# A change to a kernel

A Trainium2 kernel in raw Bass. Each change is traced through the code before it is run; then its result is given, and at the end why.

## The inputs

From the reference program:

~~~python
kernel_name = 'mk_macaron_d2_jaxref_r8_c91a48'
~~~

The reference program's inputs, by name, type and shape:

~~~text
L0_attn_x: float32 [2, 1024, 256]
L0_attn_w_qkv: float32 [6144, 256]
L0_attn_w_out: float32 [256, 2048]
L0_ffn_w_gate_up: float32 [2048, 256]
L0_ffn_w_proj: float32 [256, 1024]
L1_attn_W_Q: float32 [256, 256]
L1_attn_W_K: float32 [256, 256]
L1_attn_W_V: float32 [256, 256]
L1_ffn_gate_w: float32 [8, 256]
L1_ffn_gate_b: float32 [8]
L1_ffn_W1: float32 [8, 128, 256]
L1_ffn_W2: float32 [8, 256, 128]
L1_ffn_W3: float32 [8, 128, 256]
L1_ffn_Ws1: float32 [128, 256]
L1_ffn_Ws2: float32 [256, 128]
L1_ffn_Ws3: float32 [128, 256]
~~~

## The kernel

This version passes the check below. Parts that the changes do not touch are left out, as marked.

~~~python
import math
from collections import namedtuple
import numpy as np
import concourse.bass as bass
from concourse import mybir
from concourse.alu_op_type import AluOpType as ALU
B, S, D = 2, 1024, 256
P = 128
TT = S // P
DC = D // P
HALF = 512
NHALF = S // HALF
TPH = HALF // P
HEADS, HD = 16, 128
PAIRS = HEADS // 2
# ... lines 16 to 18 left out
NE, EI = 8, 128
# ... lines 20 to 24 left out
def shape_tables():
# ... lines 26 to 31 left out
    rope = np.stack([np.cos(ang), np.sin(ang) * sign], 1).astype(f)
    half = D // 2
# ... lines 34 to 50 left out
class Signal:
    def __init__(self, sem, stages, per_pair, per_head, first):
        self.sem, self.stages, self.per_pair, self.per_head, self.first = sem, stages, per_pair, per_head, first
    def at(self, b, n):
        done = 0
        for count, chunk in self.stages:
            if 0 < n <= count:
                return done + ((n - 1) // chunk * B + b) * chunk + (n - 1) % chunk + 1
            done, n = done + B * count, n - count
# ... lines 60 to 62 left out
    def in_pair(self, p, i):
        return self.first + p * self.per_pair + i
    def in_head(self, n, i):
        return n * self.per_head + i
def build_program(nc, x, w_qkv, w_out, w_gu, w_proj, W_Q, W_K, W_V, gate_w, gate_b, W1, W2, W3, Ws1, Ws2, Ws3,
                  t_rope, t_xpos, t_decay, t_small, t_ident, t_ones, out):
    f32, f32r, bf16, fp16 = mybir.dt.float32, mybir.dt.float32r, mybir.dt.bfloat16, mybir.dt.float16
# ... lines 70 to 72 left out
    base = -(-nc.sbuf_base // 32) * 32
    place = {"at": base}
    size_of = {f32: 4, f32r: 4, bf16: 2, fp16: 2}
    def sb(name, shape, dt):
        n = size_of[dt]
        for s in shape[1:]:
            n *= s
        t = nc.alloc_sbuf_tensor_at(name, list(shape), dt, offset=place["at"])
        place["at"] += -(-n // 32) * 32
        return t
# ... lines 83 to 184 left out
    xpos = sb("xpos", [P, 4, DC, S], f32)
    decay = sb("decay", [P, S], f32)
# ... lines 187 to 197 left out
    top_norm = place["at"]
    place["at"] = phase0
    PT_hi = sb("PT_hi", [P, 2, TT, HALF], fp16)
# ... lines 201 to 210 stand in the diff
    oT_hi = sb("oT_hi", [P, 2, D], f32r)
# ... lines 212 to 220 stand in the diff
    nbias = sb("nbias", [P, 16], f32)
    rsum = sb("rsum", [P, 16], f32)
    rinv = sb("rinv", [P, 16], f32)
    a_raw = sb("a_raw", [P, 3, 2, D], f32)
    o_raw = sb("o_raw", [P, DC, 2 * HD], f32)
    rope = sb("rope", [P, 2, S], f32)
# ... lines 227 to 246 left out
    SLOTS = 2 * TT
    BLOCKS = SLOTS // 4
    PV_LAG = 7
    P_EXP = 15
    QKO = [2, 3, 0, 1]
# ... lines 252 to 325 stand in the diff
        return body != "first"
    from contextlib import ExitStack
    ctx = ExitStack()
    with ctx:
        def signal(name, per_b=0, per_pair=0, stages=1, per_head=0, first=0):
            parts = [(per_b // stages, per_b // stages)] * stages if isinstance(per_b, int) else per_b
            return Signal(ctx.enter_context(nc.semaphore(name)), parts, per_pair, per_head, first)
        two_banks = [ctx.enter_context(nc.psum_tensor(f"banks{i}", [P, 2 * HALF], f32)) for i in range(4)]
        bank = [two_banks[i // 2][:, (i % 2) * HALF:(i % 2 + 1) * HALF] for i in range(8)]
# ... lines 335 to 380 left out
        rope_shift = signal("rope_shift", 0, 2 * 8)
        qk_psum, rope_cos_done, rope_b, rope_sum, qk_hi, qk_lo = (
            signal(n, 0, 8) for n in ("qk_psum", "rope_cos_done", "rope_b", "rope_sum", "qk_hi", "qk_lo"))
# ... lines 384 to 396 stand in the diff
        N_WP = FT // 2
        N_SETUP_ACT, N_SETUP_V = 1 + N_GU + N_WP // 2, N_WP // 2
        DOWN_BANK = [4, 5, 4, 5, 4, 5]
# ... lines 400 to 408 left out
        def weights_after(half_down, b):
            e = WEIGHTS_AFTER.get(half_down)
            return e if e and (e < NX or b < B - 1) else None
        DOWN_WITHIN = {after: DOWNS[u][1] for u, after in zip(UPS, UPS[1:])
                       if len(DOWNS.get(u, [])) == 2 and WEIGHTS_AFTER.get(DOWNS[u][0]) != after[0]}
# ... lines 414 to 423 left out
        def _(sp):
# ... lines 425 to 439 left out
            def load_expert(q):
# ... lines 441 to 443 left out
                to = moe_raw[:, q % 2]
# ... lines 445 to 455 left out
            for m in range(3):
                sp.dma_start(w_all[m][:], w_all_v[m]).then_inc(w_all_in[m].sem, 16)
            sp.dma_start(X[:, 1], x[1].rearrange("(t p) d -> p t d", p=P)).then_inc(x_in[1].sem, 16)
            sp.wait_ge(w_squared.sem, 3)
            sp.wait_ge(setup_copied.sem, N_SETUP_ACT)
            sp.wait_ge(setup_copied_v.sem, N_SETUP_V)
            sp.dma_start(rope[:], t_rope).then_inc(rope_in.sem, 16)
# ... lines 463 to 465 left out
            for i in range(3):
                sp.wait_ge(w_psum.sem, w_psum.in_head(0, i + 1))
                load_qkv(1, W_ORDER[i])
            for p in range(NP):
                n = p // B
                for z in range(SLOTS):
                    block, cols = z // 4, slice(z % 4 * P, (z % 4 + 1) * P)
                    if z % 4 == 0 and (p or block >= 2):
# ... lines 474 to 489 stand in the diff
                load_expert(q)
            sp.wait_ge(x_added.sem, x_added.before(0, 3))
            for m, w in enumerate((W_Q, W_K, W_V)):
                sp.dma_start(r_raw[:, m], w.rearrange("(c p) o -> p c o", p=P)).then_inc(ret_in.sem, 16)
            for q in range(4, 2 * B * NX):
                load_expert(q)
                if q < 8:
                    sp.dma_start(xpos[:, q - 4], t_xpos[:, q - 4]).then_inc(tables_in.sem, 16)
                if q == 8:
                    sp.dma_start(decay[:], t_decay).then_inc(tables_in.sem, 16)
            for b in range(B):
                dst = out.rearrange("b (h t p) d -> b h p t d", p=P, h=NHALF)[b:b + 1]
                for half in range(NHALF):
                    sp.wait_ge(x_added.sem, x_added.at(b, x_final(NLN, (half + 1) * TPH - 1)))
                    sp.dma_start(dst[:, half].rearrange("a p t d -> p (a t) d"),
                                 X[:, b, half * TPH:(half + 1) * TPH, :]).then_inc(x_out.sem, 16)
            sp.wait_ge(x_out.sem, B * NHALF * 16)
        @block.gpsimd
        def _(pool):
# ... lines 509 to 515 left out
            def ffn(b, f, l):
                def sum_squares(s):
# ... lines 518 to 522 left out
                    nc.gpsimd.tensor_tensor(sq_sum[:, half, ht % 2, :], sq_sum[:, half, (ht - 1) % 2, :], ff_sq[:, s % 2, :],
                                            ALU.add).then_inc(sq_added.sem, 1)
# ... lines 525 to 541 left out
            def rope_sine(j, c, order=QKO):
                half = order[j % 4] % 2
# ... lines 544 to 553 stand in the diff
                pool.wait_ge(qk_hi.sem, c(qk_hi, j + 1))
                nc.gpsimd.tensor_tensor(QK_lo[:, r, k // 2, cols], rp_q[:, j % 2, :], QK_hi[:, r, k // 2, cols],
                                        ALU.subtract).then_inc(qk_lo.sem, 1)
            def attention_pair(body, base):
                def of(sig, i, d=0):
# ... lines 559 to 583 stand in the diff
                def pre(sig, i):
                    return sig.in_pair(0, i)
                for j in range(4):
# ... lines 587 to 599 stand in the diff
                rsqrt_ln(b, l, 1)
                for i, (e, half) in enumerate(UPS):
                    if (e, half) == (NX - 1, 1) and (b, l) in following:
                        rsqrt_ln(*following[b, l], 0)
# ... lines 604 to 606 left out
                    nc.gpsimd.tensor_tensor(mT_lo[:, slot, cols], mo_h[:, i % 2, :], fl(mT_hi[:, slot, cols]),
                                            ALU.subtract).then_inc(mo_lo_done.sem, 1)
            def retention(b, l):
                rsqrt_ln(b, l, 1)
                for k, (m, oc, half) in enumerate(RET_QK):
                    pool.wait_ge(r_qhi.sem, r_qhi.at(b, k + 1))
                    cols = slice(half * HALF, (half + 1) * HALF)
                    nc.gpsimd.tensor_tensor(rq_lo[:, m, oc, cols], ra_[:, k % 2, :], fl(rq_hi[:, m, oc, cols]),
                                            ALU.subtract).then_inc(r_qlo.sem, 1)
                for i, (nh, mt, c0) in enumerate(RET_STEPS):
# ... lines 617 to 621 left out
                    nc.gpsimd.tensor_tensor(at_lo[:, mt, c0:], ra_[:, 0, c0:], fl(at_hi[:, mt, c0:]),
                                            ALU.subtract).then_inc(r_atlo[0].sem, 1)
# ... lines 624 to 635 left out
        def _(act):
            copy = ACT.Copy
# ... lines 638 to 645 left out
            def ln_hi_part(b, l, half, c, src):
                act.wait_ge(xT_psum.sem, xT_psum.at(b, l * LN_GROUPS + half * DC + c + 1))
                to = x16[:, b, c, half, 0, :] if l in LN_FP16 else xT_hi[:, c, half * HALF:(half + 1) * HALF]
# ... lines 649 to 668 left out
            def ffn(b, f, l):
# ... lines 670 to 678 left out
                def square(s):
# ... lines 680 to 682 left out
                    to = ff_sq[:, s % 2, :] if ht else sq_sum[:, half, 0, :]
# ... lines 684 to 703 left out
            def weights_hi(m, src, ready):
                act.wait_ge(w_psum.sem, ready)
# ... lines 706 to 714 stand in the diff
                nc.scalar.activation(rp_s[64:128, j % 2, :], src[0:64, :], copy).then_inc(rope_shift.sem, 1)
            def rope_hi(j, summed, order=QKO):
                r, k = j // 4, order[j % 4]
                act.wait_ge(rope_sum.sem, summed)
                nc.scalar.activation(QK_hi[:, r, k // 2, k % 2 * HALF:(k % 2 + 1) * HALF], rp_q[:, j % 2, :],
                                     copy).then_inc(qk_hi.sem, 1)
            def attention_pair(body, base):
                def of(sig, i, d=0):
                    return sig.in_pair(base + d, i)
                def of_head(sig, i, d=0):
# ... lines 725 to 738 stand in the diff
                    if z >= 4:
# ... lines 740 to 746 stand in the diff
                        act.wait_ge(op_psum.sem, of(op_psum, 2 * w, d))
                    elif has_before(body):
                        act.wait_ge(op_psum.sem, of(op_psum, 8, d - 1))
                    nc.scalar.activation(O_hi[:], bank[4 + w % 2], copy).then_inc(o_hi_done.sem, 1)
                def side_work(side):
                    src = bank[side.bank]
                    if side.name == "qk":
                        act.wait_ge(rope_b.sem, of(rope_b, side.i - 1, side.d))
                        rope_shift_step(side.i, src, of(qk_psum, side.i + 1, side.d))
# ... lines 756 to 762 stand in the diff
                    elif side.name == "wo":
# ... lines 764 to 799 stand in the diff
            def expert_weights_hi(q):
                act.wait_ge(mo_wT.sem, 2 * q + 1)
                nc.scalar.activation(w13_hi[q % LAG][:].rearrange("p a c i -> p (a c i)"), bank[6], copy).then_inc(mo_whi.sem, 1)
                act.wait_ge(mo_wT.sem, 2 * q + 2)
                nc.scalar.activation(w2_hi[q % LAG][:], bank[7][:, 0:D], copy).then_inc(mo_whi.sem, 1)
            def experts(b, m, l):
                def silu_hi(e, half):
# ... lines 807 to 813 left out
                    nc.scalar.activation(mT_hi[:, (q0 + e) % LAG, half * HALF:(half + 1) * HALF], mo_h[:, i % 2, :],
                                         copy).then_inc(mo_hi_done.sem, 1)
                def logits_copy(half):
                    act.wait_ge(lgT_psum.sem, lgT_psum.at(b, m * NHALF + half + 1))
                    nc.scalar.activation(lgT[:, half * HALF:(half + 1) * HALF], bank[4 + half][0:NE, :], copy).then_inc(lgT_copied.sem, 1)
# ... lines 819 to 845 left out
            def retention_weights_rotated(part):
                act.wait_ge(r_lo_done.sem, 2)
                of, to = ((r_hi, r_rot_hi), (r_lo, r_rot_lo))[part]
                for m in range(2):
                    src = fl(of[:, m]).rearrange("p c (i two) -> p c i two", two=2)
# ... lines 851 to 893 left out
        def _(dve):
# ... lines 895 to 899 left out
            def ln_variance(b, l, half):
                step = [(NHALF * l + half) * N_LN_STEPS]
                tiles = slice(half * TPH, (half + 1) * TPH)
                def done(ins):
                    step[0] += 1
                    ins.then_inc(ln_step.sem, 1)
                def joined():
                    dve.wait_ge(ln_step.sem, ln_step.at(b, step[0]))
                mean_e, m2_e, mean_o, m2_o = (stats[:, b, tiles, i] for i in (1, 2, 4, 5))
                mean_, dev_, ve_ = (x[:, b, tiles] for x in (mean, dev, ve))
                dve.wait_ge(ln_stats.sem, ln_stats.at(b, l * TT + (half + 1) * TPH))
                done(nc.vector.tensor_tensor(mean_, mean_e, mean_o, ALU.add))
                done(nc.vector.tensor_tensor(dev_, mean_e, mean_o, ALU.subtract))
                done(nc.vector.tensor_tensor(ve_, m2_e, m2_o, ALU.add))
                joined()
                done(nc.vector.tensor_scalar(mean_, mean_, 0.5, None, ALU.mult))
                done(nc.vector.scalar_tensor_tensor(dev_, dev_, 0.25, dev_, ALU.mult, ALU.mult))
                done(nc.vector.tensor_scalar(ve_, ve_, 1.0 / D, LN_EPS, ALU.mult, ALU.add))
                joined()
                nc.vector.tensor_tensor(ve_, ve_, dev_, ALU.add).then_inc(ln_var.sem, 1)
# ... lines 920 to 924 left out
            def ln_lo_part(b, l, half, c, src):
                dve.wait_ge(xT_hi_done.sem, xT_hi_done.at(b, l * LN_GROUPS + half * DC + c + 1))
                cols = slice(half * HALF, (half + 1) * HALF)
                to, of = ((x16[:, b, c, half, 1, :], x16[:, b, c, half, 0, :]) if l in LN_FP16 else
# ... lines 929 to 1006 left out
            def ffn(b, f, l):
# ... lines 1008 to 1025 left out
                def add(t):
# ... lines 1027 to 1076 left out
                down(1)
            def weights_lo(m, src, ready):
                dve.wait_ge(w_hi_done.sem, ready)
# ... lines 1080 to 1094 stand in the diff
                def of_head(sig, i, d=0):
                    return sig.in_head((base + d) // B, i)
                def maximum(z):
                    dve.wait_ge(s_ready.sem, of(s_ready, z + 1))
                    nc.vector.tensor_reduce(nmax[:, z:z + 1], two_banks[z % 2][:], AX, ALU.max, negate=True).then_inc(max_done.sem, 1)
# ... lines 1100 to 1108 stand in the diff
                def out_lo(w, d):
                    dve.wait_ge(o_hi_done.sem, of(o_hi_done, w + 1, d))
                    nc.vector.tensor_tensor(O_lo[:], bank[4 + w % 2], fl(O_hi[:]), ALU.subtract).then_inc(o_lo_done.sem, 1)
# ... lines 1112 to 1123 stand in the diff
                    elif side.name == "wo":
                        dve.wait_ge(wo_hi_done.sem, of_head(wo_hi_done, 1))
                        nc.vector.scalar_tensor_tensor(oT_lo[:].rearrange("p r d -> p (r d)"), src, w_back[:, 2:3],
                                                       fl(oT_hi[:].rearrange("p r d -> p (r d)")), ALU.mult,
                                                       ALU.subtract).then_inc(wo_lo_done.sem, 1)
                def add_head(side):
                    dve.wait_ge(op_psum.sem, of(op_psum, side.i + 1, side.d))
                    dve.wait_ge(rinv_done.sem, of(rinv_done, side.i // 2 + 1, side.d))
                    for j in range(2):
                        q = 2 * side.i + j
                        t = q % TT
                        of_x = (base + side.d) % B
                        nc.vector.scalar_tensor_tensor(X[:, of_x, t, :], bank[side.bank][:, j * D:(j + 1) * D], rinv[:, q:q + 1],
                                                       X[:, of_x, t, :], ALU.mult, ALU.add).then_inc(x_added.sem, 1)
                        if body in ("last", "tail") and side.d < 0 and q >= TT:
                            ln_statistics(of_x, 2, t)
                for s in range(SLOTS if has_slots(body) else TAIL):
                    if has_slots(body):
# ... lines 1142 to 1153 stand in the diff
                        if s == 1 and has_before(body):
                            sum_inverse(BLOCKS - 1, -1)
                        if s > 1 and has_slots(body):
                            sum_inverse(s // 4 - 1, 0)
                    for side in SIDES[body][s]:
                        if side.name == "op":
# ... lines 1160 to 1176 stand in the diff
                    dve.wait_ge(qk_hi.sem, pre(qk_hi, j + 1))
                    nc.vector.tensor_tensor(QK_lo[part], rp_q[:, j % 2, :], QK_hi[part], ALU.subtract).then_inc(qk_lo.sem, 1)
# ... lines 1179 to 1201 stand in the diff
            def router_best(b, m):
                step = [m * N_ROUTER]
                def done(ins):
# ... lines 1205 to 1211 left out
                bias = gb[:].unsqueeze(1).broadcast_to([P, TT, NE])
                ranks = rank.unsqueeze(1).broadcast_to([P, TT, NE])
                dve.wait_ge(mo_logits.sem, mo_logits.at(b, m + 1))
                done(nc.vector.tensor_copy(LG, bank[4][:, 0:TT * NE].rearrange("p (t e) -> p t e", t=TT)))
                done(nc.vector.tensor_reduce(mx[:], LG, AX, ALU.max))
                done(nc.vector.tensor_tensor(shifted, LG, wide(mx), ALU.subtract))
# ... lines 1218 to 1227 left out
            def router_second(b, m):
                step = [m * N_ROUTER + 12]
                def done(ins):
# ... lines 1231 to 1237 left out
                bias = gb[:].unsqueeze(1).broadcast_to([P, TT, NE])
# ... lines 1239 to 1248 left out
            def experts(b, m, l):
# ... lines 1250 to 1258 left out
                def add(e, half):
# ... lines 1260 to 1300 left out
            def retention(b, l):
# ... lines 1302 to 1330 left out
                def add(t):
# ... lines 1332 to 1382 left out
        def _(pe):
            nc.disable_value_cache = False
            def split3(to, hi, lo, rhs_hi, rhs_lo, first, last):
                nc.tensor.matmul(to, hi, rhs_hi, start=first, stop=False)
                nc.tensor.matmul(to, hi, rhs_lo, start=False, stop=False)
                return nc.tensor.matmul(to, lo, rhs_hi, start=False, stop=last)
# ... lines 1389 to 1404 left out
            for i, (c, r0) in enumerate(SETUP_GU):
# ... lines 1406 to 1411 left out
                for j in range(4):
                    src = q_out[:, (r0 + j) * 4 + 2 * c:(r0 + j) * 4 + 2 * c + 2, :].rearrange("p g k -> p (g k)")
# ... lines 1414 to 1416 left out
            for i in range(N_WP):
                pe.wait_ge(setup_copied.sem, 1 + N_GU - N_WP + i + 1)
                for j in range(4):
                    ht, r = 2 * i + j // 2, j % 2
                    g0 = NG_GU + r * (FF // GROUP) + ht * 2
                    src = q_out[:, g0:g0 + 2, :].rearrange("p g k -> p (g k)")
# ... lines 1423 to 1426 left out
            def ffn(b, f, l):
# ... lines 1428 to 1433 left out
                def up(s):
# ... lines 1435 to 1439 left out
                    for o, sig in ((0, gate_ready), (FF, up_ready)):
                        to = bank[2 * (s % 2) + (o > 0)]
# ... lines 1442 to 1447 left out
                def down(half):
# ... lines 1449 to 1454 left out
                    for t in range(half * TPH, (half + 1) * TPH):
# ... lines 1456 to 1460 left out
                        to = bank[banks[t]]
# ... lines 1462 to 1514 left out
            def attention_pair(body, base):
                def of(sig, i, d=0):
                    return sig.in_pair(base + d, i)
                def of_head(sig, i, d=0):
                    return sig.in_head((base + d) // B, i)
                def scores_of(z):
# ... lines 1521 to 1525 left out
                    elif has_before(body):
                        pe.wait_ge(exp_done.sem, of(exp_done, z - 1 + SLOTS, -1))
                    for half in range(NHALF):
                        if body == "first" and z < 2 and half == 0:
                            continue
                        cols = slice(half * HALF, (half + 1) * HALF)
                        last = split3(two_banks[z % 2][:, cols], QK_hi[:, r, 0, q], QK_lo[:, r, 0, q],
                                      QK_hi[:, r, 1, cols], QK_lo[:, r, 1, cols], True, True)
                    last.then_inc(s_ready.sem, 1)
                def times_v(part, d):
                    w, quarter = part // 4, part % 4
                    hw = slice(w // 2 * HD, (w // 2 + 1) * HD)
                    if quarter == 0:
                        if w >= 2:
                            pe.wait_ge(o_lo_done.sem, of(o_lo_done, w - 1, d))
                        elif has_before(body):
                            pe.wait_ge(o_lo_done.sem, of(o_lo_done, w - 1 + BLOCKS, d - 1))
                        for i in range(4):
                            pe.wait_ge(pt_in[i].sem, of(pt_in[i], 32 * (w + 1), d))
# ... lines 1545 to 1551 stand in the diff
                    name, d, i = after
# ... lines 1553 to 1559 stand in the diff
                        pe.wait_ge(w_lo_done.sem, of_head(w_lo_done, W_ORDER.index(i) + 1, d))
                    elif name == "ln":
# ... lines 1562 to 1565 left out
                def side_work(side):
                    to, d, i = bank[side.bank], side.d, side.i
                    bank_free(side.after)
                    if side.name == "qk":
                        pe.wait_ge(w_lo_done.sem, of_head(w_lo_done, W_ORDER.index(QKO[i % 4] // 2) + 1, d))
                        if body == "first" and d:
                            x_ready(1, 1, QKO[i % 4] % 2)
                        project((base + d) % B, i, to)
                    elif side.name == "v":
                        pe.wait_ge(w_lo_done.sem, of_head(w_lo_done, 3, d))
                        values((base + d) % B, i, to)
# ... lines 1577 to 1606 left out
            def attention():
                def pre(sig, i):
                    return sig.in_pair(0, i)
# ... lines 1610 to 1621 left out
                pe.wait_ge(qk_lo.sem, pre(qk_lo, 2))
                for z in range(2):
# ... lines 1624 to 1630 stand in the diff
            def expert_weights(q):
                pe.wait_ge(moe_in[q % 2].sem, 48 * (q // 2 + 1))
# ... lines 1633 to 1814 left out
~~~

## The check

Each version is built for the chip and then run in the instruction-level simulator with its race detector on. The run must end, and the outputs must be finite and agree with the reference within bounds. A version can fail by a data race, a semaphore race, a deadlock, NaN or inf, wrong values, a read of memory that it has not written, or a refusal by the build. The simulator fills memory that was never written with NaN and refuses most reads of bytes that still belong to an earlier tile. The race detector takes semaphore waits and drains, with what follows from them, as order. Queue order serves between TensorE's matmuls and transposes, except in the row-tile case below; on another engine it does not order a compute instruction's write after an earlier compute instruction's read, whatever the distance. It also counts as data races, when nothing orders them, two engines on one PSUM bank and 32-partition quadrant, reads included; two matmuls from different row tiles of one tiling mode into one bank and quadrant; and two Pool instructions in which different Q7 cores both read or both write the same 16 partitions, the cores being counted from each operand's start partition. A wait on an engine's compute instruction covers its earlier compute instructions. Most reads of SBUF or PSUM bytes last written under another tensor's name are refused, padding included.

## Change 1, to the kernel above

~~~diff
--- before.py
+++ after.py
@@ -201,10 +201,11 @@
     PT_lo = sb("PT_lo", [P, 2, TT, HALF], fp16)
     QK_hi = sb("QK_hi", [P, 2, 2, S], fp16)
     QK_lo = sb("QK_lo", [P, 2, 2, S], fp16)
-    V_hi = sb("V_hi", [P, TT, 2 * HD], fp16)
-    V_lo = sb("V_lo", [P, TT, 2 * HD], fp16)
+    V_hi = sb("V_hi", [P, 2, TT, 2 * HD], fp16)
+    V_lo = sb("V_lo", [P, 2, TT, 2 * HD], fp16)
     Ph = sb("Ph", [P, 4, S], fp16)
     Pl = sb("Pl", [P, 4, S], fp16)
+    rp_q = sb("rp_q", [P, 2, HALF], f32)
     place["at"] = max(place["at"], top_ffn)
     aT_hi = sb("aT_hi", [P, 3, DC, 2 * HD], fp16)
     aT_lo = sb("aT_lo", [P, 3, DC, 2 * HD], fp16)
@@ -212,9 +213,7 @@
     oT_lo = sb("oT_lo", [P, 2, D], f32r)
     O_hi = sb("O_hi", [P, HALF], f32r)
     O_lo = sb("O_lo", [P, HALF], f32r)
-    rp_a = sb("rp_a", [P, 2, HALF], f32)
-    rp_q = sb("rp_q", [P, 2, HALF], f32)
-    Pm = sb("Pm", [P, 2, S], f32)
+    Pm = sb("Pm", [P, 3, S], f32)
     rp_s = sb("rp_s", [P, 2, HALF], f32)
     rp_b = sb("rp_b", [P, 2, HALF], f32)
     nmax = sb("nmax", [P, 16], f32)
@@ -252,74 +251,75 @@
     PRE_QKO = [2, 0, 3, 1]
     QK_READY = {0: 3, 4: 4, 8: 7, 12: 8}
     W_ORDER = [1, 0, 2]
-    LO_POOL = (3, 5, 6, 7, 8, 13)
     Side = namedtuple("Side", "name d i bank after")
     op0, op1, op2, op3, op4, op5, op6, op7 = (("op", -1, k) for k in range(8))
     always = {
-        0: [Side("qk", 0, 4, 6, ("qk", 0, 3)), Side(*op1, 7, op0)],
-        1: [Side("qk", 0, 5, 7, op1)],
-        2: [],
-        3: [Side("v", 0, 0, 7, ("qk", 0, 5)), Side(*op2, 6, ("qk", 0, 4))],
-        4: [Side("qk", 0, 6, 6, op2), Side(*op3, 7, ("v", 0, 0))],
-        5: [Side("v", 0, 1, 7, op3)],
-        6: [Side("qk", 0, 7, 6, ("qk", 0, 6))],
-        7: [Side("v", 0, 2, 7, ("v", 0, 1)), Side(*op4, 6, ("qk", 0, 7))],
-        8: [Side("v", 0, 3, 6, op4), Side(*op5, 7, ("v", 0, 2))],
-        9: [Side("qk", 1, 0, 7, op5)],
-        10: [],
-        11: [Side("qk", 1, 1, 7, ("qk", 1, 0)), Side(*op6, 6, ("v", 0, 3))],
-        12: [Side("qk", 1, 2, 6, op6), Side(*op7, 7, ("qk", 1, 1))],
-        14: [Side("qk", 1, 3, 6, ("qk", 1, 2))]}
+        0: [Side("qk", 0, 5, 6, ("qk", 0, 4)), Side(*op2, 7, ("v", 0, 1))],
+        1: [],
+        2: [Side("qk", 0, 6, 6, ("qk", 0, 5)), Side(*op3, 7, op2)],
+        3: [Side("v", 0, 2, 7, op3)],
+        4: [Side("qk", 0, 7, 6, ("qk", 0, 6)), Side(*op4, 7, ("v", 0, 2))],
+        5: [Side("v", 0, 3, 7, op4)],
+        6: [Side("qk", 1, 0, 6, ("qk", 0, 7)), Side(*op5, 7, ("v", 0, 3))],
+        7: [],
+        8: [Side("qk", 1, 1, 6, ("qk", 1, 0)), Side(*op6, 7, op5)],
+        9: [],
+        10: [Side("qk", 1, 2, 6, ("qk", 1, 1)), Side(*op7, 7, op6)],
+        11: [],
+        12: [Side("qk", 1, 3, 6, ("qk", 1, 2)), Side("op", 0, 0, 7, op7)],
+        13: [Side("v", 1, 0, 7, ("op", 0, 0))],
+        14: [Side("qk", 1, 4, 6, ("qk", 1, 3)), Side("op", 0, 1, 7, ("v", 1, 0))],
+        15: [Side("v", 1, 1, 7, ("op", 0, 1))]}
     SIDES = {}
     SIDES["even"] = {**always,
-        13: [Side("wo", 0, 0, 7, op7)],
-        15: [Side("op", 0, 0, 7, ("wo", 0, 0))]}
+        11: [Side("wo", 0, 0, 7, op7)],
+        12: [Side("qk", 1, 3, 6, ("qk", 1, 2)), Side("op", 0, 0, 7, ("wo", 0, 0))]}
     SIDES["odd"] = {**always,
-        2: [Side("w", 1, 1, 6, ("qk", 0, 4))],
-        3: [Side("v", 0, 0, 7, ("qk", 0, 5)), Side(*op2, 6, ("w", 1, 1))],
-        10: [Side("w", 1, 0, 6, ("v", 0, 3))],
-        11: [Side("qk", 1, 1, 7, ("qk", 1, 0)), Side(*op6, 6, ("w", 1, 0))],
-        13: [Side("w", 1, 2, 7, op7)],
-        15: [Side("op", 0, 0, 7, ("w", 1, 2))]}
+        1: [Side("w", 1, 1, 7, op2)],
+        2: [Side("qk", 0, 6, 6, ("qk", 0, 5)), Side(*op3, 7, ("w", 1, 1))],
+        7: [Side("w", 1, 0, 7, op5)],
+        8: [Side("qk", 1, 1, 6, ("qk", 1, 0)), Side(*op6, 7, ("w", 1, 0))],
+        9: [Side("w", 1, 2, 7, op6)],
+        10: [Side("qk", 1, 2, 6, ("qk", 1, 1)), Side(*op7, 7, ("w", 1, 2))]}
     SIDES["first"] = {
         0: [Side("qk", 0, 4, 6, ("v", 0, 1))],
         1: [Side("qk", 0, 5, 7, ("v", 0, 0))],
-        2: [Side("ln", 1, 0, 6, ("qk", 0, 4))],
-        3: [Side("ln", 1, 1, 7, ("qk", 0, 5))],
-        4: [Side("qk", 0, 6, 6, ("ln", 1, 0))],
-        5: [Side("ln", 1, 2, 7, ("ln", 1, 1))],
-        6: [Side("qk", 0, 7, 6, ("qk", 0, 6))],
-        7: [Side("v", 0, 2, 7, ("ln", 1, 2))],
-        8: [Side("v", 0, 3, 6, ("qk", 0, 7)), Side("ln", 1, 3, 7, ("v", 0, 2))],
-        9: [Side("qk", 1, 0, 7, ("ln", 1, 3))],
-        10: [],
-        11: [Side("qk", 1, 1, 7, ("qk", 1, 0))],
-        12: [Side("qk", 1, 2, 6, ("v", 0, 3))],
-        13: [Side("wo", 0, 0, 7, ("qk", 1, 1))],
-        14: [Side("qk", 1, 3, 6, ("qk", 1, 2))],
-        15: [Side("op", 0, 0, 7, ("wo", 0, 0))]}
+        2: [Side("qk", 0, 6, 6, ("qk", 0, 4))],
+        3: [Side("ln", 1, 0, 7, ("qk", 0, 5))],
+        4: [Side("qk", 0, 7, 6, ("qk", 0, 6))],
+        5: [Side("ln", 1, 1, 7, ("ln", 1, 0))],
+        6: [Side("ln", 1, 2, 6, ("qk", 0, 7))],
+        7: [Side("v", 0, 2, 7, ("ln", 1, 1))],
+        8: [Side("qk", 1, 0, 6, ("ln", 1, 2)), Side("v", 0, 3, 7, ("v", 0, 2))],
+        9: [Side("ln", 1, 3, 7, ("v", 0, 3))],
+        10: [Side("qk", 1, 1, 6, ("qk", 1, 0)), Side("v", 1, 0, 7, ("ln", 1, 3))],
+        11: [Side("wo", 0, 0, 7, ("v", 1, 0))],
+        12: [Side("qk", 1, 2, 6, ("qk", 1, 1)), Side("op", 0, 0, 7, ("wo", 0, 0))],
+        13: [Side("v", 1, 1, 7, ("op", 0, 0))],
+        14: [Side("qk", 1, 3, 6, ("qk", 1, 2)), Side("op", 0, 1, 7, ("v", 1, 1))],
+        15: [Side("qk", 1, 4, 7, ("op", 0, 1))]}
+    SIDES["second"] = {**SIDES["odd"],
+        0: [Side("qk", 0, 5, 6, ("qk", 0, 3)), Side(*op2, 7, ("qk", 0, 4))]}
     SIDES["last"] = {**{s: [side for side in sides if side.d < 1] for s, sides in always.items()},
-        11: [Side(*op6, 6, ("v", 0, 3))],
-        12: [Side(*op7, 7, op5)],
-        13: [Side("ln", 1, 0, 7, op7)],
-        14: [Side("ln", 1, 1, 6, op6)],
-        15: [Side("op", 0, 0, 7, ("ln", 1, 0))]}
+        11: [Side("ln", 1, 0, 7, op7)],
+        12: [Side("op", 0, 0, 7, ("ln", 1, 0))],
+        13: [Side("ln", 1, 1, 7, ("op", 0, 0))],
+        14: [Side("op", 0, 1, 7, ("ln", 1, 1))]}
     SIDES["tail"] = {s: [] for s in range(SLOTS)}
     SIDES["tail"].update({
-        0: [Side(*op1, 6, ("ln", 0, 1))],
-        2: [Side(*op2, 7, op0)], 3: [Side(*op3, 6, op1)],
-        4: [Side(*op4, 7, op2)], 5: [Side(*op5, 6, op3)],
-        8: [Side(*op6, 7, op4)], 9: [Side(*op7, 6, op5)]})
+        0: [Side(*op2, 6, ("qk", -1, 7))], 1: [Side(*op3, 7, op1)],
+        4: [Side(*op4, 6, op2)], 5: [Side(*op5, 7, op3)],
+        8: [Side(*op6, 6, op4)], 9: [Side(*op7, 7, op5)]})
     TAIL = 10
     LN_SIDE = {"first": (1, 1), "last": (0, 2), "tail": (0, 2)}
     NP = B * PAIRS
     def block_done(s, body):
-        if body == "tail":
-            return {1: (1, -1), 4: (2, -1), 7: (3, -1)}.get(s)
-        done = {13: (0, 0), 1: (1, -1), 5: (2, -1), 9: (3, -1)}.get(s)
-        return done if done and (body != "first" or done[1] == 0) else None
+        done = {11: (0, 0), 15: (1, 0), 3: (2, -1), 7: (3, -1)}.get(s)
+        return done if done and (body != "first" or done[1] == 0) and (body != "tail" or done[1] < 0) else None
     def pv_part(s):
         return (s - PV_LAG, 0) if s >= PV_LAG else (s - PV_LAG + SLOTS, -1)
+    def body_of(p):
+        return {0: "first", 1: "second", NP - 1: "last", NP: "tail"}.get(p, "odd" if p % B else "even")
     def has_slots(body):
         return body != "tail"
     def has_before(body):
@@ -384,13 +384,11 @@
         v_psum, v_hi_done, v_lo_done = (signal(n, 0, 4) for n in ("v_psum", "v_hi_done", "v_lo_done"))
         s_ready, max_done, bias_done, exp_done, ph_done = (
             signal(n, 0, SLOTS) for n in ("s_ready", "max_done", "bias_done", "exp_done", "ph_done"))
-        pl_done, pl_done_pool = signal("pl_done", 0, SLOTS - len(LO_POOL)), signal("pl_done_pool", 0, len(LO_POOL))
+        pl_done = signal("pl_done", 0, SLOTS)
         pt_in = [signal(f"pt_in{i}", 0, 2 * 16 * BLOCKS) for i in range(4)]
         pv_done, rinv_done = signal("pv_done", 0, 4 * BLOCKS), signal("rinv_done", 0, BLOCKS)
         o_hi_done, o_lo_done = signal("o_hi_done", 0, BLOCKS), signal("o_lo_done", 0, BLOCKS)
         op_psum = signal("op_psum", 0, 8)
-        def lo_before(z, pooled):
-            return sum((k in LO_POOL) == pooled for k in range(z + 1))
         SETUP_GU = [(c, r0) for r0 in range(0, 2 * FT, 4) for c in range(DC)]
         SETUP_BANK = [0, 1, 3, 4]
         N_GU = len(SETUP_GU)
@@ -474,16 +472,13 @@
                         sp.wait_ge(pv_done.sem, pv_done.in_pair(p, 4 * (block - 1)))
                     sp.wait_ge(ph_done.sem, ph_done.in_pair(p, z + 1))
                     sp.dma_start_transpose(out=PT_hi[:, block % 2, :, cols], in_=Ph[:, z % 4, :]).then_inc(pt_in[z % 4].sem, 16)
-                    if z in LO_POOL:
-                        sp.wait_ge(pl_done_pool.sem, pl_done_pool.in_pair(p, lo_before(z, True)))
-                    else:
-                        sp.wait_ge(pl_done.sem, pl_done.in_pair(p, lo_before(z, False)))
+                    sp.wait_ge(pl_done.sem, pl_done.in_pair(p, z + 1))
                     sp.dma_start_transpose(out=PT_lo[:, block % 2, :, cols], in_=Pl[:, z % 4, :]).then_inc(pt_in[z % 4].sem, 16)
-                    if p % B and z in (5, 11, 14) and n + 2 < PAIRS:
-                        i = (5, 11, 14).index(z)
+                    if p % B and z in (3, 9, 11) and n + 2 < PAIRS:
+                        i = (3, 9, 11).index(z)
                         sp.wait_ge(w_psum.sem, w_psum.in_head(n + 1, i + 1))
                         load_qkv(n + 2, W_ORDER[i])
-                    if p % B == 0 and z == 14 and n + 1 < PAIRS:
+                    if p % B == 0 and z == 13 and n + 1 < PAIRS:
                         sp.wait_ge(wo_psum.sem, wo_psum.in_head(n, 1))
                         load_wo(n + 1)
             for q in (2, 3):
@@ -544,10 +539,6 @@
                 pool.wait_ge(rope_shift.sem, c(rope_shift, 2 * (j + 1)))
                 nc.gpsimd.tensor_tensor(rp_b[:, j % 2, :], rp_s[:, j % 2, :], rope[:, 1, half * HALF:(half + 1) * HALF],
                                         ALU.mult).then_inc(rope_b.sem, 1)
-            def rope_add(j, c):
-                pool.wait_ge(rope_b.sem, c(rope_b, j + 1))
-                pool.wait_ge(rope_cos_done.sem, c(rope_cos_done, j + 1))
-                nc.gpsimd.tensor_tensor(rp_q[:, j % 2, :], rp_a[:, j % 2, :], rp_b[:, j % 2, :], ALU.add).then_inc(rope_sum.sem, 1)
             def rope_lo(j, c):
                 r, k = j // 4, QKO[j % 4]
                 cols = slice(k % 2 * HALF, (k % 2 + 1) * HALF)
@@ -559,25 +550,32 @@
                     return sig.in_pair(base + d, i)
                 def of_head(sig, i, d=0):
                     return sig.in_head((base + d) // B, i)
-                for s in range(SLOTS):
-                    for side in SIDES[body].get(s - 1, []):
-                        if side.name == "qk":
+                def probs_lo(z, d):
+                    k = ((base + d) * SLOTS + z) % 3
+                    pool.wait_ge(ph_done.sem, of(ph_done, z + 1, d))
+                    nc.gpsimd.tensor_tensor(Pl[:, z % 4, :], Pm[:, k, :], Ph[:, z % 4, :], ALU.subtract).then_inc(pl_done.sem, 1)
+                def sides_of(s):
+                    if s >= 0:
+                        return [side for side in SIDES[body][s] if side.name == "qk"]
+                    if has_before(body):
+                        return [side._replace(d=side.d - 1) for side in SIDES[body_of(base - 1)][s + SLOTS] if side.name == "qk"]
+                    return []
+                for s in range(SLOTS if has_slots(body) else 1):
+                    if has_slots(body):
+                        for side in sides_of(s - 1):
                             c = (lambda sig, i, d=side.d: of(sig, i, d))
                             pool.wait_ge(rope_sum.sem, c(rope_sum, side.i - 1))
                             rope_sine(side.i, c)
-                            pool.wait_ge(qk_lo.sem, c(qk_lo, side.i - 1))
-                            rope_add(side.i, c)
-                    z = s - 1
-                    if z in LO_POOL:
-                        pool.wait_ge(ph_done.sem, of(ph_done, z + 1))
-                        nc.gpsimd.tensor_tensor(Pl[:, z % 4, :], Pm[:, z % 2, :], Ph[:, z % 4, :],
-                                                ALU.subtract).then_inc(pl_done_pool.sem, 1)
-                    for side in SIDES[body].get(s - 2, []):
-                        if side.name == "qk":
+                    if s:
+                        probs_lo(s - 1, 0)
+                    elif has_before(body):
+                        probs_lo(SLOTS - 1, -1)
+                    if has_slots(body):
+                        if s == 0 and body == "first":
+                            rope_lo(3, of)
+                        for side in sides_of(s - 3):
                             rope_lo(side.i, lambda sig, i, d=side.d: of(sig, i, d))
-                    if s == 0:
-                        rope_lo(3, of)
-                    if body == "last" and s == 10:
+                    if body == "last" and s == 8:
                         rsqrt_ln(0, 2, 0)
             def attention():
                 pool.wait_ge(rope_in.sem, 16)
@@ -587,13 +585,11 @@
                     if j >= 2:
                         pool.wait_ge(rope_sum.sem, pre(rope_sum, j - 1))
                     rope_sine(j, pre, PRE_QKO)
-                pool.wait_ge(rope_sum.sem, pre(rope_sum, 3))
-                pool.wait_ge(qk_lo.sem, pre(qk_lo, 2))
-                rope_add(3, pre)
                 for half in range(NHALF):
                     rsqrt_ln(1, 1, half)
                 attention_pair("first", 0)
-                for p in range(1, NP - 1):
+                attention_pair("second", 1)
+                for p in range(2, NP - 1):
                     attention_pair("odd" if p % B else "even", p)
                 attention_pair("last", NP - 1)
             def experts(b, m, l):
@@ -706,9 +702,9 @@
                 act.wait_ge(w_scales.sem, N_SCALES)
                 nc.scalar.activation(aT_hi[:, m].rearrange("p c o -> p (c o)"), src, copy,
                                      scale=w_inv[:, m:m + 1]).then_inc(w_hi_done.sem, 1)
-            def values_hi(i, src, ready):
+            def values_hi(k, i, src, ready):
                 act.wait_ge(v_psum.sem, ready)
-                nc.scalar.activation(V_hi[:, 2 * i:2 * i + 2, :].rearrange("p t o -> p (t o)"), src, copy).then_inc(v_hi_done.sem, 1)
+                nc.scalar.activation(V_hi[:, k, 2 * i:2 * i + 2, :].rearrange("p t o -> p (t o)"), src, copy).then_inc(v_hi_done.sem, 1)
             def rope_shift_step(j, src, ready):
                 act.wait_ge(qk_psum.sem, ready)
                 nc.scalar.activation(rp_s[0:64, j % 2, :], src[64:128, :], copy).then_inc(rope_shift.sem, 1)
@@ -725,14 +721,12 @@
                     return sig.in_head((base + d) // B, i)
                 def exponentials(z):
                     act.wait_ge(bias_done.sem, of(bias_done, z + 1))
-                    if z >= 2:
-                        if z - 2 in LO_POOL:
-                            act.wait_ge(pl_done_pool.sem, of(pl_done_pool, lo_before(z - 2, True)))
-                        else:
-                            act.wait_ge(pl_done.sem, of(pl_done, lo_before(z - 2, False)))
+                    k = (base * SLOTS + z) % 3
+                    if z >= 3:
+                        act.wait_ge(pl_done.sem, of(pl_done, z - 2))
                     elif has_before(body):
-                        act.wait_ge(pl_done.sem, of(pl_done, lo_before(z - 2 + SLOTS, False), -1))
-                    nc.scalar.activation(Pm[:, z % 2, :], two_banks[z % 2][:], ACT.Exp, bias=nbias[:, z:z + 1],
+                        act.wait_ge(pl_done.sem, of(pl_done, z - 2 + SLOTS, -1))
+                    nc.scalar.activation(Pm[:, k, :], two_banks[z % 2][:], ACT.Exp, bias=nbias[:, z:z + 1],
                                          scale=s_scale[:], accum_out=rsum[:, z:z + 1]).then_inc(exp_done.sem, 1)
                 def probs_hi(z):
                     act.wait_ge(exp_done.sem, of(exp_done, z + 1))
@@ -740,7 +734,7 @@
                         act.wait_ge(pt_in[z % 4].sem, of(pt_in[z % 4], 32 * (z // 4)))
                     elif has_before(body):
                         act.wait_ge(pt_in[z % 4].sem, of(pt_in[z % 4], 32 * BLOCKS, -1))
-                    nc.scalar.activation(Ph[:, z % 4, :], Pm[:, z % 2, :], copy).then_inc(ph_done.sem, 1)
+                    nc.scalar.activation(Ph[:, z % 4, :], Pm[:, (base * SLOTS + z) % 3, :], copy).then_inc(ph_done.sem, 1)
                 def out_hi(w, d):
                     act.wait_ge(pv_done.sem, of(pv_done, 4 * w + 4, d))
                     if w:
@@ -756,7 +750,7 @@
                     elif side.name == "w":
                         weights_hi(side.i, src, of_head(w_psum, W_ORDER.index(side.i) + 1, side.d))
                     elif side.name == "v":
-                        values_hi(side.i, src, of(v_psum, side.i + 1, side.d))
+                        values_hi((base + side.d) % 2, side.i, src, of(v_psum, side.i + 1, side.d))
                     elif side.name == "ln":
                         of_x, l = LN_SIDE[body]
                         ln_hi_part(of_x, l, side.i // DC, side.i % DC, src)
@@ -764,36 +758,42 @@
                         act.wait_ge(wo_psum.sem, of_head(wo_psum, 1))
                         nc.scalar.activation(oT_hi[:].rearrange("p r d -> p (r d)"), src, copy,
                                              scale=w_back[:, 2:3]).then_inc(wo_hi_done.sem, 1)
+                def sides_of(s):
+                    if s >= 0:
+                        return [side for side in SIDES[body][s] if side.name == "qk"]
+                    if has_before(body):
+                        return [side._replace(d=side.d - 1) for side in SIDES[body_of(base - 1)][s + SLOTS] if side.name == "qk"]
+                    return []
                 for s in range(SLOTS if has_slots(body) else TAIL):
                     if block_done(s, body):
                         out_hi(*block_done(s, body))
                     if has_slots(body):
                         exponentials(s)
-                    for side in SIDES[body].get(s - 2, []):
-                        if side.name == "qk":
-                            rope_hi(side.i, of(rope_sum, side.i + 1, side.d))
-                    if s == 0 and has_slots(body):
-                        rope_hi(3, of(rope_sum, 4))
-                    if has_slots(body):
-                        probs_hi(s)
                     for side in SIDES[body][s]:
                         side_work(side)
+                    if has_slots(body):
+                        if s == 0 and body == "first":
+                            rope_hi(3, of(rope_sum, 4))
+                        for side in sides_of(s - 2):
+                            rope_hi(side.i, of(rope_sum, side.i + 1, side.d))
+                        probs_hi(s)
             def attention():
                 def pre(sig, i):
                     return sig.in_pair(0, i)
                 rope_shift_step(0, bank[3], pre(qk_psum, 1))
                 rope_shift_step(1, bank[0], pre(qk_psum, 2))
-                values_hi(0, bank[7], pre(v_psum, 1))
+                values_hi(0, 0, bank[7], pre(v_psum, 1))
                 rope_hi(0, pre(rope_sum, 1), PRE_QKO)
                 rope_hi(1, pre(rope_sum, 2), PRE_QKO)
-                values_hi(1, bank[6], pre(v_psum, 2))
+                values_hi(0, 1, bank[6], pre(v_psum, 2))
                 act.wait_ge(rope_b.sem, pre(rope_b, 1))
                 rope_shift_step(2, bank[4], pre(qk_psum, 3))
                 act.wait_ge(rope_b.sem, pre(rope_b, 2))
                 rope_shift_step(3, bank[5], pre(qk_psum, 4))
                 rope_hi(2, pre(rope_sum, 3), PRE_QKO)
                 attention_pair("first", 0)
-                for p in range(1, NP - 1):
+                attention_pair("second", 1)
+                for p in range(2, NP - 1):
                     attention_pair("odd" if p % B else "even", p)
                 attention_pair("last", NP - 1)
                 attention_pair("tail", NP)
@@ -1080,15 +1080,18 @@
                 nc.vector.scalar_tensor_tensor(aT_lo[:, m].rearrange("p c o -> p (c o)"), src, w_inv[:, m:m + 1],
                                                aT_hi[:, m].rearrange("p c o -> p (c o)"), ALU.mult,
                                                ALU.subtract).then_inc(w_lo_done.sem, 1)
-            def values_lo(i, src, ready):
+            def values_lo(k, i, src, ready):
                 dve.wait_ge(v_hi_done.sem, ready)
-                to, of = (x[:, 2 * i:2 * i + 2, :].rearrange("p t o -> p (t o)") for x in (V_lo, V_hi))
+                to, of = (x[:, k, 2 * i:2 * i + 2, :].rearrange("p t o -> p (t o)") for x in (V_lo, V_hi))
                 nc.vector.tensor_tensor(to, src, of, ALU.subtract).then_inc(v_lo_done.sem, 1)
             def rope_cos(j, src, shifted, order=QKO):
                 half = order[j % 4] % 2
                 dve.wait_ge(rope_shift.sem, shifted)
-                nc.vector.tensor_tensor(rp_a[:, j % 2, :], src, rope[:, 0, half * HALF:(half + 1) * HALF],
-                                        ALU.mult).then_inc(rope_cos_done.sem, 1)
+                nc.vector.tensor_tensor(src, src, rope[:, 0, half * HALF:(half + 1) * HALF], ALU.mult).then_inc(rope_cos_done.sem, 1)
+            def rope_add(j, src, c):
+                dve.wait_ge(rope_cos_done.sem, c(rope_cos_done, j + 1))
+                dve.wait_ge(rope_b.sem, c(rope_b, j + 1))
+                nc.vector.tensor_tensor(rp_q[:, j % 2, :], src, rp_b[:, j % 2, :], ALU.add).then_inc(rope_sum.sem, 1)
             def attention_pair(body, base):
                 def of(sig, i, d=0):
                     return sig.in_pair(base + d, i)
@@ -1100,9 +1103,6 @@
                     dve.wait_ge(max_done.sem, of(max_done, z + 1))
                     nc.vector.tensor_scalar(nbias[:, z:z + 1], nmax[:, z:z + 1], s_scale[:], P_EXP * math.log(2.0),
                                             ALU.mult, ALU.add).then_inc(bias_done.sem, 1)
-                def probs_lo(z, d):
-                    dve.wait_ge(ph_done.sem, of(ph_done, z + 1, d))
-                    nc.vector.tensor_tensor(Pl[:, z % 4, :], Pm[:, z % 2, :], Ph[:, z % 4, :], ALU.subtract).then_inc(pl_done.sem, 1)
                 def sum_inverse(w, d):
                     dve.wait_ge(exp_done.sem, of(exp_done, 4 * w + 4, d))
                     nc.vector.reciprocal(rinv[:, 4 * w:4 * w + 4], rsum[:, 4 * w:4 * w + 4]).then_inc(rinv_done.sem, 1)
@@ -1112,12 +1112,13 @@
                 def second_part(side):
                     src = bank[side.bank]
                     if side.name == "qk":
-                        dve.wait_ge(rope_sum.sem, of(rope_sum, side.i - 1, side.d))
                         rope_cos(side.i, src, of(rope_shift, 2 * (side.i + 1), side.d))
+                        dve.wait_ge(qk_lo.sem, of(qk_lo, side.i - 1, side.d))
+                        rope_add(side.i, src, lambda sig, i: of(sig, i, side.d))
                     elif side.name == "w":
                         weights_lo(side.i, src, of_head(w_hi_done, W_ORDER.index(side.i) + 1, side.d))
                     elif side.name == "v":
-                        values_lo(side.i, src, of(v_hi_done, side.i + 1, side.d))
+                        values_lo((base + side.d) % 2, side.i, src, of(v_hi_done, side.i + 1, side.d))
                     elif side.name == "ln":
                         of_x, l = LN_SIDE[body]
                         ln_lo_part(of_x, l, side.i // DC, side.i % DC, src)
@@ -1142,12 +1143,8 @@
                         maximum(s)
                     if body == "tail" and block_done(s, body):
                         out_lo(*block_done(s, body))
-                    for side in SIDES[body].get(s - 1, []):
-                        second_part(side)
-                    if s == 0 and has_before(body):
-                        probs_lo(SLOTS - 1, -1)
-                    if s and has_slots(body) and s - 1 not in LO_POOL:
-                        probs_lo(s - 1, 0)
+                    for side in SIDES[body][s - 1] if s else SIDES[body_of(base - 1)][SLOTS - 1] if has_before(body) else []:
+                        second_part(side if s else side._replace(d=side.d - 1))
                     if body != "tail" and block_done(s, body):
                         out_lo(*block_done(s, body))
                     if s % 4 == 1:
@@ -1160,17 +1157,13 @@
                             add_head(side)
                     if body == "first" and s in (1, 4):
                         ln_normalise(1, 1, (1, 4).index(s))
+                    if body == "last" and s == 7:
+                        ln_variance(0, 2, 0)
                     if body == "last" and s == 9:
-                        ln_variance(0, 2, 0)
-                    if body == "last" and s == 11:
                         ln_normalise(0, 2, 0)
             def attention():
                 def pre(sig, i):
                     return sig.in_pair(0, i)
-                def rope_add(j):
-                    dve.wait_ge(rope_cos_done.sem, pre(rope_cos_done, j + 1))
-                    dve.wait_ge(rope_b.sem, pre(rope_b, j + 1))
-                    nc.vector.tensor_tensor(rp_q[:, j % 2, :], rp_a[:, j % 2, :], rp_b[:, j % 2, :], ALU.add).then_inc(rope_sum.sem, 1)
                 def rope_lo(j):
                     k = PRE_QKO[j]
                     part = (slice(None), 0, k // 2, slice(k % 2 * HALF, (k % 2 + 1) * HALF))
@@ -1179,23 +1172,24 @@
                 dve.wait_ge(rope_in.sem, 16)
                 rope_cos(0, bank[3], pre(rope_shift, 2), PRE_QKO)
                 rope_cos(1, bank[0], pre(rope_shift, 4), PRE_QKO)
-                rope_add(0)
-                rope_add(1)
-                values_lo(0, bank[7], pre(v_hi_done, 1))
+                rope_add(0, bank[3], pre)
+                rope_add(1, bank[0], pre)
+                values_lo(0, 0, bank[7], pre(v_hi_done, 1))
                 rope_lo(0)
                 rope_lo(1)
-                dve.wait_ge(rope_sum.sem, pre(rope_sum, 1))
                 rope_cos(2, bank[4], pre(rope_shift, 6), PRE_QKO)
                 dve.wait_ge(qk_lo.sem, pre(qk_lo, 1))
-                rope_add(2)
+                rope_add(2, bank[4], pre)
                 rope_lo(2)
-                values_lo(1, bank[6], pre(v_hi_done, 2))
-                dve.wait_ge(rope_sum.sem, pre(rope_sum, 2))
+                values_lo(0, 1, bank[6], pre(v_hi_done, 2))
                 rope_cos(3, bank[5], pre(rope_shift, 8), PRE_QKO)
+                dve.wait_ge(qk_lo.sem, pre(qk_lo, 2))
+                rope_add(3, bank[5], pre)
                 for half in range(NHALF):
                     ln_variance(1, 1, half)
                 attention_pair("first", 0)
-                for p in range(1, NP - 1):
+                attention_pair("second", 1)
+                for p in range(2, NP - 1):
                     attention_pair("odd" if p % B else "even", p)
                 attention_pair("last", NP - 1)
                 attention_pair("tail", NP)
@@ -1545,7 +1539,7 @@
                     if w == 0:
                         pe.wait_ge(v_lo_done.sem, of(v_lo_done, quarter + 1, d))
                     for kt in (2 * quarter, 2 * quarter + 1):
-                        done = split3(bank[4 + w % 2], V_hi[:, kt, hw], V_lo[:, kt, hw], PT_hi[:, w % 2, kt, :], PT_lo[:, w % 2, kt, :],
+                        done = split3(bank[4 + w % 2], V_hi[:, (base + d) % 2, kt, hw], V_lo[:, (base + d) % 2, kt, hw], PT_hi[:, w % 2, kt, :], PT_lo[:, w % 2, kt, :],
                                       kt == 0, kt == TT - 1)
                     done.then_inc(pv_done.sem, 1)
                 def bank_free(after):
@@ -1553,7 +1547,7 @@
                     if name == "op":
                         pe.wait_ge(x_added.sem, of(x_added, 2 * (i + 1), d))
                     elif name == "qk":
-                        pe.wait_ge(rope_cos_done.sem, of(rope_cos_done, i + 1, d))
+                        pe.wait_ge(rope_sum.sem, of(rope_sum, i + 1, d))
                     elif name == "v":
                         pe.wait_ge(v_lo_done.sem, of(v_lo_done, i + 1, d))
                     elif name == "w":
@@ -1624,7 +1618,8 @@
                     q, cols = slice(z * P, (z + 1) * P), slice(0, HALF)
                     split3(two_banks[z][:, cols], QK_hi[:, 0, 0, q], QK_lo[:, 0, 0, q], QK_hi[:, 0, 1, cols], QK_lo[:, 0, 1, cols], True, True)
                 attention_pair("first", 0)
-                for p in range(1, NP - 1):
+                attention_pair("second", 1)
+                for p in range(2, NP - 1):
                     attention_pair("odd" if p % B else "even", p)
                 attention_pair("last", NP - 1)
                 attention_pair("tail", NP)
~~~

### Trace

1. The diff, in its order:
- Buffers: `V_hi`/`V_lo` gain a pair index of 2. `rp_a` goes, `rp_q` moves, and `Pm` goes from 2 to 3 slots.
- Tables: `LO_POOL` goes. `always` and all `SIDES` are rescheduled on banks 6 and 7, and "second" and `body_of` are new. `block_done` becomes 11, 15, 3, 7.
- Semaphores: `pl_done_pool` is removed and `pl_done` has 16 counts per pair.
- SP: one wait, `pl_done.in_pair(p, z + 1)`, and new load slots (3, 9, 11 and 13).
- Pool: `rope_add` goes, and every `probs_lo` is now here. The loop is `range(SLOTS if has_slots(body) else 1)`. The driver is first, second, the middle pairs, last.
- ACT: `Pm` is indexed mod 3, `V_hi` by pair, and side work precedes `rope_hi` and `probs_hi`.
- DVE: `rope_cos` works in place in PSUM, `rope_add` reads PSUM, `probs_lo` goes, and the sides of slot 15 are finished in the next body.
- PE: V is indexed by pair, a "qk" bank is freed by `rope_sum`, and "second" is added.

2. Space. V grows by 2 x 4096 bytes and `Pm` by 4096, while `rp_a` gives back 4096, so the net is at most +8192 bytes per partition. `max(place["at"], top_ffn)` can absorb part of it. `phase0` and `top_ffn` lie in omitted lines, so no total can be formed.

3. Is the in-place `rope_cos` legal and ordered? It is `tensor_tensor(src, src, rope[...])`, with one PSUM input, one SBUF input and an fp32 PSUM output. The Trainium skill's PSUM page allows VectorE one PSUM tensor input and 4-byte writes. ACT's two reads of `src` come first, since `dve.wait_ge(rope_shift.sem, shifted)` asks for 2(j+1). `rope_add` then waits `rope_cos_done` j+1 and `rope_b` j+1, and PE takes the bank back only at `rope_sum` i+1. In the prologue, banks 3 and 0 pass to scores after `qk_lo` reaches 2, which follows sums 0 and 1. Closed.

4. Are the rope buffers safe across slots?
- `rp_q[j%2]`: written after `qk_lo` count i-1, so j-2 has been read.
- `rp_b`: Pool waits `rope_sum` i-1.
- `rp_s`: ACT waits `rope_b` i-1.
- For i=0, d=1, `in_pair` is linear, so count -1 of pair p+1 means index 6 of pair p.
- Tightest place: "first" slot 15 has qk(1,4) and "second" slot 0 has qk(0,5). DVE at slot 1 waits `qk_lo` count 4, whose index 3 Pool issues at slot 1 from `sides_of(-2)`. That needs `qk_hi` 4, issued by ACT at slot 0. There is no cycle.

5. QK reuse. qk(1,0) at slot 6 overwrites K in r=0. `rope_hi` runs at slot 8 after `exponentials(8)`, which waits `bias_done` 9 and hence `s_ready` 9, so scores 0..8 are complete. qk(1,4) at slot 14 has its `rope_hi` in the next slot 0, after `exponentials(0)` there, so scores 8..15 of the old pair are complete. Both writes are ordered.

6. `Pm` mod 3. With base=0, z=0,1,2,3 use k=0,1,2,0, and z=3 waits `pl_done` count 1, which is z=0. For pair 1, z=0 has k=16%3=1, last used by z=13 of pair 0 (13%3=1). The wait is `of(pl_done, 14, -1)`, which covers z=13. In Pool, `((base + d) * SLOTS + z) % 3` gives the same k. `Ph[z%4]` and `Pl[z%4]` are held by the `pt_in` wait in `probs_hi`. The reuse is ordered.

7. V, weights and output:
- v(1,0) at slot 13 writes V[(base+1)%2], last read by pair base-1's PV at slot 6. PE orders that read before `v_psum`, which ACT waits on.
- K weights are replaced at slot 1, after qk 5 at slot 0. Q weights go at slot 7, after qk 7 at slot 4. V weights go at slot 9, after v 3 at slot 5.
- "even" `wo` at slot 11 follows op7 at slot 10.
- In `rinv`, block 0 is renewed at slot 5 and the old op1 ran at slot 14 of the body before. Block 1 is renewed at slot 9, after op3 at slot 2.
All of these hold.

8. Do the new table lookups exist? `SIDES[body][s]` has keys 0..15 in `always`, "first", "last" and "tail". "second" inherits them from "odd". In the tail, DVE at s=0 reads `SIDES["last"][15]`, which filters to an empty list. Bank 6 in the tail is freed by ("qk",-1,7), its last user in "last". No lookup fails.

9. Who issues `probs_lo(15)` of each pair? Pool's body does `if s: probs_lo(s - 1, 0)` and `elif has_before(body): probs_lo(SLOTS - 1, -1)`. Inside a body the slots give z=0..14, and z=15 comes at s=0 of the following body:
- "first": s=1..15 gives z=0..14, so `pl_done` is 15.
- "second": s=0 gives z=15 of pair 0, making 16, and s=1..15 takes it to 31.
- Middle pair p=8: on entry the count is 8*16-1=127. s=0 makes it 128, and it ends at 143.
- "last", base=NP-1=15 (B=2, PAIRS=8, NP=16): on entry 239, s=0 makes 240, and s=15 does z=14 for 255.

10. What follows "last" on Pool? The hunk shows `attention_pair("last", NP - 1)` and, as the adjacent context line, `def experts(b, m, l):`. The one-trip loop `range(SLOTS if has_slots(body) else 1)` would produce z=15 of pair 15 in a "tail" call, but `attention()` makes none. ACT, DVE and PE all have `attention_pair("tail", NP)`.

11. Could an omitted driver line call the tail on Pool? Before the change Pool's body looped `for s in range(SLOTS)` and issued `LO_POOL` work for z=3, 5, 6, ... whatever the body. A tail call would have waited on `ph_done` values of a pair 16 that ACT never produces, so the passing code cannot have made one. The omitted lines are unchanged. The old last residual came from DVE, via `if s == 0 and has_before(body): probs_lo(SLOTS - 1, -1)` in its tail. That function and call are deleted, and no other printed line increments `pl_done`.

12. Who waits for count 256? SP at p=15, z=15 executes `sp.wait_ge(pl_done.sem, pl_done.in_pair(p, z + 1))`. With `per_pair` 16 that is `first` + 15*16 + 16 = 256 (`first` is 0), while the semaphore stops at 255. SP never issues the last `PT_lo` transpose, so `pt_in[3]` gets only 16 of its last 32. In the tail, PE's `times_v` with w=3 waits `of(pt_in[i], 32 * 4, d)` for i=3 and stops. `pv_done` for block 3, then `out_hi(3, -1)` on ACT at tail slot 7 and `out_lo` on DVE, stop behind it. SP also never reaches the later expert loads or the output stores. Nothing frees Pool to add the missing increment, since no such instruction is in its stream.

13. Weighing. The hang is certain on every schedule, at the end of the attention phase. The ring accesses checked before that point are ordered. An SBUF overflow at build is a small remaining risk because the total cannot be formed. The forecast is a deadlock: SP waits for `pl_done` 256 with 255 increments in existence.

Verdict before the run: it deadlocks (chance of passing: 3 in 100).

### Result

The version deadlocked.

~~~text
DeadlockException: Deadlock detected!
simulate(): machine quiescent with 31 timeline(s) still parked — deadlock:
  core 0 I-10354: parked on SemWait { wait: SyncWait { sync_type: semaphore, id: 225, ant_name: Some("op_psum"), wait_mode: sem_ge_imm, wait_value: Some(125), wait_reg: None }, receive_overhead_ns: 11 }
  core 0 I-1354: parked on SemWait { wait: SyncWait { sync_type: semaphore, id: 216, ant_name: Some("pl_done"), wait_mode: sem_ge_imm, wait_value: Some(256), wait_reg: None }, receive_overhead_ns: 0 }
  core 0 I-19994: parked on SemWait { wait: SyncWait { sync_type: semaphore, id: 220, ant_name: Some("pt_in3"), wait_mode: sem_ge_imm, wait_value: Some(2048), wait_reg: None }, receive_overhead_ns: 29 }
  core 0 I-2787: parked on SemWait { wait: SyncWait { sync_type: semaphore, id: 127, ant_name: Some("ln_var"), wait_mode: sem_ge_imm, wait_value: Some(10), wait_reg: None }, receive_overhead_ns: 35 }
  core 0 I-2789: parked on DeviceAcquir
~~~

## Trying a fix

Steps 9 to 12 found this: the parked `pl_done` wait for 256 is SP's at p=15, z=15, with 255 increments issued. `pt_in3` at 2048 is 15*128 + 128, PE's block 3 wait in the tail; `op_psum` at 125 is 15*8 + 5, DVE's op4 behind it. The message is cut after that.

~~~diff
--- before.py
+++ after.py
@@ -593,4 +593,5 @@
                     attention_pair("odd" if p % B else "even", p)
                 attention_pair("last", NP - 1)
+                attention_pair("tail", NP)
             def experts(b, m, l):
                 rsqrt_ln(b, l, 1)
~~~

The tail call runs one trip on Pool and issues only `probs_lo(15, -1)`: it waits for `ph_done` 256, reads `Pm` slot 255 % 3 = 0, the slot ACT wrote, and raises `pl_done` to 256. It adds no buffer and no wait on tail work, so no cycle is visible. What remains is the handover after attention: op6 and op7 now use banks 6 and 7 in exchanged places, and the left-out later phases may rest on the old order. A pass is the likelier result. Chance of passing: 82 in 100.

The patched version passed the check.

The run confirms that the missing 256th `pl_done` increment was the fault, and no second failure shows in the simulator; the patched version was not run on a chip. The cut message is a little longer than the text above the patch suggests: it also prints a `ln_var` wait for 10 and the start of one more parked line. The patch cures the fault: Pool now does the last subtraction that SP's transpose needs. It gives up nothing of the change, and ACT, DVE and PE already had the tail call. The forecast's doubt about banks 6 and 7 was a guess at left-out lines, and the check reported no fault there.

## Why change 1 failed

The rule that decides the case comes from the code: a wait for at least a count is met only if that many increments exist in the engines' streams. Before the change DVE raised the last one, through `if s == 0 and has_before(body): probs_lo(SLOTS - 1, -1)` in its tail body. A chip would hang too, since the Trainium skill's page on debugging hangs names unsatisfiable semaphore waits as a cause.

The trace in hindsight. The forecast of a deadlock was right, and steps 9, 10 and 12 decided it.

Step 12 is imprecise where it says that `out_lo` on DVE stops behind `out_hi`. DVE stops earlier, in tail slot 4: PE halts in slot 3, so op4 is never issued, and `add_head` waits for its `op_psum` count.

Step 11 reasoned past left-out driver lines, but the context line `def experts(b, m, l):` directly after the "last" call already excludes a tail call there. Step 5 rests on the left-out start of `scores_of` for which half of QK each score reads.

The space doubt of step 2 is settled, since the version was built and simulated. The ring orders of steps 3 to 7 are supported in the simulator by the patched version, which keeps those lines and passed.

To carry over. When the last deferred step of a software pipeline moves from one engine to another, check that the new engine's stream also issues that step for the last pair, in a drain body or elsewhere, and count its increments for the last pair against the largest wait.
